# A change to a kernel

A Trainium2 kernel in raw Bass. Each change is traced through the code before it is run; then its result is given, and at the end why.

## The inputs

From the reference program:

~~~python
kernel_name = 'mk_adaln_d1_jaxref_r8_5e7944'
~~~

The reference program's inputs, by name, type and shape:

~~~text
L0_attn_x: float32 [16, 512, 128]
L0_attn_w_qkv: float32 [3072, 128]
L0_attn_w_out: float32 [128, 1024]
L0_ffn_Wqkv: float32 [384, 128]
L0_ffn_bqkv: float32 [384]
L0_ffn_Wo: float32 [128, 128]
L0_ffn_bo: float32 [128]
L0_ffn_g1: float32 [128]
L0_ffn_be1: float32 [128]
L0_ffn_g2: float32 [128]
L0_ffn_be2: float32 [128]
L0_ffn_Wg: float32 [8, 128]
L0_ffn_W1: float32 [8, 128, 512]
L0_ffn_b1: float32 [8, 512]
L0_ffn_W2: float32 [8, 512, 128]
L0_ffn_b2: float32 [8, 128]
L0_c: float32 [16, 128]
L0_wmod: float32 [128, 768]
~~~

## The kernel

This version passes the check below. Parts that the changes do not touch are left out, as marked.

~~~python
from contextlib import ExitStack
import concourse.bass as bass
from concourse import mybir
F32 = mybir.dt.float32
F32R = mybir.dt.float32r
BF = mybir.dt.bfloat16
I32 = mybir.dt.int32
U32 = mybir.dt.uint32
ALU = mybir.AluOpType
ACT = mybir.ActivationFunctionType
AX = mybir.AxisListType
P = 128
NB, T, C = 16, 512, 128
NH, G = 16, 8
NI = NB * G
NT = NB * T // P
# ... lines 17 to 22 stand in the diff
    def __init__(self, eng, sem):
        self.eng, self.sem, self.n, self.todo = eng, sem, 0, []
    def add(self, *ops, waits=(), done=None):
        self.todo.append((ops, waits, done))
    def run(self, k=10 ** 6):
        while self.todo and k:
            ops, waits, done = self.todo.pop(0)
            self.eng.wait_ge(self.sem, self.n)
            for w in waits:
                self.eng.wait_ge(*w)
            for op in ops:
                ins = op()
            if done is not None:
                ins.then_inc(done, 1)
            else:
                ins.then_inc(self.sem, 1)
                self.n += 1
            k -= 1
# ... lines 41 to 49 left out
def center(ch, n, src, dst, st, mv, rs, waits=(), done=None, out_waits=()):
    dve = ch.eng
    ch.add(*each(n, lambda j: dve.bn_stats(st[:, j, :], src[:, j, :])), waits=waits)
    ch.add(*each(n, lambda j: dve.bn_aggr(mv[:, j, :], st[:, j, :])))
    ch.add(lambda: dve.tensor_scalar(rs[:, 2, :], mv[:, :, 1], EPS, None, ALU.add))
    rsqrt(ch, rs[:, 0, :], rs[:, 2, :], rs[:, 1, :])
    ch.add(*each(n, lambda j: dve.tensor_scalar(dst[:, j, :], src[:, j, :], mv[:, j, 0:1], rs[:, 0, j:j + 1],
                                                ALU.subtract, ALU.mult)), waits=out_waits, done=done)
def gates(ch, m, tmp):
    dve, g, sc = ch.eng, m[:, 2 * C:], m[:, C:2 * C]
    ch.add(lambda: dve.tensor_scalar(sc, sc, 1.0, None, ALU.add),
           lambda: dve.tensor_scalar(tmp, g, 0.0, 2.0, ALU.is_ge, ALU.mult))
    ch.add(lambda: dve.tensor_scalar(tmp, tmp, -1.0, None, ALU.add),
           lambda: dve.scalar_tensor_tensor(out=g, in0=g, scalar=-1.0, in1=g, op0=ALU.mult, op1=ALU.max))
    ch.add(lambda: dve.scalar_tensor_tensor(out=g, in0=g, scalar=0.25, in1=tmp, op0=ALU.max, op1=ALU.mult))
# ... lines 65 to 71 stand in the diff
            return ctx.enter_context(nc.sbuf_tensor(name, shape, dt))
        def sem(name):
            return top.enter_context(nc.semaphore(name))
        banks = [top.enter_context(nc.psum_tensor(f"bank{i}", [P, 512], F32)) for i in range(8)]
        ident = sbt(top, "ident", [P, P])
        identb = sbt(top, "identb", [P, P], BF)
# ... lines 78 to 84 left out
        s_pre = sem("s_pre")
# ... lines 86 to 91 left out
        wo = sbt(p1, "wo", [P, G, C])
        mska = sbt(p1, "mska", [P, 2, 2, 160], BF)
        mskt = sbt(p1, "mskt", [P, 2, 160], BF)
        zrow = sbt(p1, "zrow", [P, RW])
        xt = [sbt(p1, f"xt{n}", [P, 4, C]) for n in range(4)]
        hh = sbt(p1, "hh", [P, 4, C])
        st = sbt(p1, "st", [P, 4, 6])
        mv = sbt(p1, "mv", [P, 4, 2])
        rs = sbt(p1, "rs", [P, 4, 4])
# ... lines 101 to 116 left out
        with nc.Block() as blk:
            @blk.sync
            def _(sp):
                sp.dma_start(xt[0][:, :, :], x_d[:, 0:4, :]).then_inc(s_x[0], 16)
                for dst, src in ((ct, "ct"), (wmod, "wmod"), (ident, "ident"), (mf, "masks")):
                    sp.dma_start(dst[:, :], a[src]).then_inc(s_ld, 16)
                sp.dma_start(wf3[:, :], a["wqkv"]).then_inc(s_w3, 16)
                for dst, src in ((cos, "cos"), (sin, "sin"), (b1t, "b1")):
                    sp.dma_start(dst[:, :], a[src]).then_inc(s_lw, 16)
                sp.dma_start(wo[:, :, :], a["wo"]).then_inc(s_lw, 16)
                sp.wait_ge(s_ld, 16 * 4)
                sp.wait_ge(s_lw, 16 * 4)
            @blk.gpsimd
            def _(pool):
                pool.memset(zrow[:, :], 0.0).then_inc(s_z, 1)
                pool.wait_ge(s_z, 1)
                pool.memset(zrow[:, RW - 1:RW].bitcast(I32), OOB).then_inc(s_z, 1)
            @blk.scalar
            def _(act):
                act.wait_ge(s_ld, 16 * 4)
                act.activation(ctw[:, 0, :], ct[:, :], ACT.Exp, scale=-1.0).then_inc(s_e, 1)
                for b in range(NB):
                    act.wait_ge(s_m, b + 1)
                    act.activation(mod[:, b, :], banks[b % 4][:, 0:384], ACT.Copy).then_inc(s_mev, 1)
                act.wait_ge(s_m, NB + 1)
                act.activation(modp[:, :], banks[4][:, 0:384], ACT.Copy).then_inc(s_mev, 1)
# ... lines 143 to 145 left out
            def _(pe):
# ... lines 147 to 152 left out
                pe.matmul(banks[4][:, 0:384], ctb[:, :], wmod[:, 384:768], start=True, stop=True).then_inc(s_m, 1)
            @blk.vector
            def _(dve):
                n = [0]
                def link(ins):
                    n[0] += 1
                    ins.then_inc(s_c, 1)
                    dve.wait_ge(s_c, n[0])
                ch = Chain(dve, s_pr)
                center(ch, 4, xt[0], hh, st, mv, rs, waits=[(s_x[0], 16)], done=s_hh)
# ... lines 163 to 168 left out
                dve.tensor_copy(ctb[:, :].rearrange("p (r b) -> p r b", b=NB),
                                ctw[:, 2:3, :].to_broadcast([P, 8, NB])).then_inc(s_bc, 1)
# ... lines 171 to 225 left out
        LB, LM, LS, LP, LV, LT, LO = 1, 2, 3, 4, 5, 6, 7
        SLOTS = NI + LO
        PJ, SC, OB, ACC = [banks[0], banks[1]], [banks[2], banks[3], banks[4]], [banks[5], banks[6]], banks[7]
        plan = [("xn", 0)]
# ... lines 230 to 264 left out
        with nc.Block() as blk:
            @blk.sync
            def _(sp):
                def x_in(b):
                    sp.dma_start(xt[b % 4][:, :, :], x_d[:, 4 * b:4 * b + 4, :]).then_inc(s_x[b % 4], 16)
                for b in range(1, 4):
                    x_in(b)
                sp.wait_ge(s_z, 2)
                sent = 0
                for i in range(NI + LO):
                    if i < NI:
                        sp.wait_ge(s_rope, 4 * i + 4)
                        if i >= 2:
                            sp.wait_ge(s_add, i - 1)
# ... lines 279 to 286 stand in the diff
                        sp.wait_ge(s_x1, b + 1)
                        sp.dma_start(x1_d.rearrange("(j p) b c -> b p j c", p=P)[b], x1[b % 2][:, :, :])\
                          .then_inc(s_x1d[b % 2], 16)
                        if b + 4 < NB:
# ... lines 291 to 297 stand in the diff
                    kind = w[0]
                    if w in pj_use:
                        n = pj_use[w]
                        bank = PJ[n % 2]
                        if n >= 2:
                            pe.wait_ge(*consumed(pj_list[n - 2]))
                    elif w in sc_use:
                        n = sc_use[w]
                        bank = SC[n % 3]
                        if n >= 3:
                            pe.wait_ge(*consumed(sc_list[n - 3]))
                    if kind == "rope":
# ... lines 310 to 316 left out
                        pe.matmul(bank[:, :], wl[:, o:o + P], x0[:, :], start=False, stop=True).then_inc(s_pj, 1)
                    elif kind == "v":
# ... lines 319 to 323 left out
                        pe.matmul(bank[:, :], x1_, wh[:, o:o + 512], start=False, stop=True).then_inc(s_pj, 1)
# ... lines 325 to 348 left out
                    elif kind == "st":
                        _, i, j = w
                        W = width(j)
# ... lines 352 to 395 left out
            def _(dve):
                n = [0]
                def link(ins):
                    n[0] += 1
                    ins.then_inc(s_c1, 1)
                    dve.wait_ge(s_c1, n[0])
                ch = Chain(dve, s_pr)
                ch.n = first_steps[0]
                def prep(b):
# ... lines 405 to 409 left out
                    if b:
                        center(ch, 4, x, hh, st, mv, rs, waits=[(s_x[b % 4], 16 * (b // 4 + 1))])
# ... lines 412 to 421 left out
                    ch.add(*each(4, lambda j: dve.tensor_scalar(xn[:, j, :], hh[:, j, :], rs[:, 0, j:j + 1], None,
                                                                ALU.mult)),
                           waits=[(s_pj, pj_use[("xn", b - 1)] + 1)] if b else [], done=s_xn)
                def x_low(b):
                    dve.wait_ge(s_xh, b + 1)
                    dve.tensor_tensor(xl[b % 2][:, :], PJ[pj_use[("xn", b)] % 2][:, :], xh[b % 2][:, :].bitcast(F32),
                                      ALU.subtract).then_inc(s_xl, 1)
# ... lines 429 to 432 left out
                for s in range(SLOTS):
                    for j in range(4):
                        i = s - LM
                        if 0 <= i < NI:
                            u = sc_use[("mx", i, j)]
                            dve.wait_ge(s_sc, u + 1)
                            if i >= 2 and j == 0:
                                dve.wait_ge(s_sc, sc_use[("st", i - 2, 3)] + 1)
                            dve.tensor_reduce(mb[i % 2][:, j, :], heads(SC[u % 3]), AX.X, ALU.max).then_inc(s_mx, 1)
# ... lines 442 to 451 left out
                        if 0 <= i < NI and j == 2:
                            dve.wait_ge(s_qh, i + 1)
                            if i >= 3:
                                dve.wait_ge(s_sc, sc_use[("st", i - 3, 3)] + 1)
# ... lines 456 to 461 left out
                        if 0 <= i < NI and j % 2 == 1:
# ... lines 463 to 469 left out
                            dve.tensor_tensor(dst, o[:, :, 0:64], rc[:, jj, :].unsqueeze(2).to_broadcast([P, 4, 64]),
                                              ALU.mult).then_inc(s_nrm, 1)
                        if s < NI and j == 3:
# ... lines 473 to 475 left out
                            dve.tensor_tensor(vl[b % 2][:, jj, 8 * h:8 * h + 8, :],
                                              PJ[pj_use[("v", *key)] % 2][:, :].rearrange("p (h d) -> p h d", h=8),
                                              vh[b % 2][:, jj, 8 * h:8 * h + 8, 0:64], ALU.subtract).then_inc(s_vl, 1)
# ... lines 479 to 484 left out
                        if 0 <= i < NI and i % G == G - 1 and j == 0:
# ... lines 486 to 492 left out
                            dve.tensor_tensor(y, y, xt[b % 4][:, :, :], ALU.add).then_inc(s_x1, 1)
            @blk.gpsimd
            def _(pool):
# ... lines 496 to 505 left out
                for s in range(SLOTS):
                    i = s - LP
                    if 0 <= i < NI:
# ... lines 509 to 512 left out
                        pool.tensor_tensor(pl[i % 2][:, :, :, :].rearrange(f), pt[i % 2][:, :, :, :].rearrange(f),
                                           ph[i % 2][:, :, :, :].rearrange(f), ALU.subtract).then_inc(s_pl, 1)
                    i = s - LB
                    if 0 <= i < NI:
                        pool.wait_ge(s_kh, i + 1)
                        if i >= 3:
                            pool.wait_ge(s_sc, sc_use[("st", i - 3, 3)] + 1)
# ... lines 520 to 531 left out
            def _(act):
# ... lines 533 to 540 left out
                for s in range(SLOTS):
                    for j in range(4):
# ... lines 543 to 561 left out
                        if 0 <= i < NI:
                            u = sc_use[("st", i, j)]
                            W = width(j)
# ... lines 565 to 570 left out
                        if 0 <= i < NI and j == 1:
                            act.wait_ge(s_add, i + 1)
                            if i >= 3:
                                act.wait_ge(s_sc, sc_use[("st", i - 3, 3)] + 1)
# ... lines 575 to 591 left out
        phase2(nc, a, out, top, sbt, sem, banks, x1_d, xs_d,
               (ident, identb, negib, b1t, modp), debug)
def phase2(nc, a, out, top, sbt, sem, banks, x1_d, xs_d, keep, debug):
    ident, identb, negib, b1t, modp = keep
    NQ = NT // 4
# ... lines 597 to 602 stand in the diff
    bc = sbt(p2, "bc", [P, 6, C])
    gg = sbt(p2, "gg", [P, 2, C])
    blk_m = sbt(p2, "blkm", [P, 4 * P], BF)
    xq = [sbt(p2, f"xq{n}", [P, 4, C]) for n in range(2)]
    ht = [sbt(p2, f"ht{n}", [P, 4, C]) for n in range(2)]
    h2 = [sbt(p2, f"h2{n}", [P, 4, C]) for n in range(2)]
# ... lines 609 to 613 left out
    kt = [sbt(p2, f"fkt{n}", [P, 4 * P]) for n in range(2)]
    va = [sbt(p2, f"fva{n}", [P, 4, 4, 33]) for n in range(2)]
    mb = sbt(p2, "fmb", [P, 4, 4], BF)
    pt = [sbt(p2, f"fpt{n}", [P, 4, P]) for n in range(2)]
    rc = sbt(p2, "frc", [P, 2, 8])
    ob = [sbt(p2, f"fob{n}", [P, 4, C]) for n in range(2)]
# ... lines 620 to 625 stand in the diff
    rs = [sbt(p2, f"frs{n}", [P, 3, 4]) for n in range(2)]
    s_l2 = sem("s_l2")
    s_l3 = sem("s_l3")
    s_xq = [sem("s_xq0"), sem("s_xq1")]
    s_i2 = sem("s_i2")
    s_p0 = sem("s_p0")
    s_d1 = sem("s_d1")
    s_h2 = sem("s_h2")
# ... lines 634 to 639 stand in the diff
    s_ke = sem("s_ke")
    s_ve = sem("s_ve")
    s_s2 = sem("s_s2")
    s_mx = sem("s_fmx")
    s_ex = sem("s_fex")
    s_pv = sem("s_fpv")
    s_nr = sem("s_fnr")
    s_oe = sem("s_oe")
    s_u = sem("s_u")
    s_d2 = sem("s_d2")
    s_y = sem("s_y")
    s_ye = sem("s_ye")
    s_le = sem("s_le")
# ... lines 653 to 659 stand in the diff
        for j in range(4):
            if s < NQ:
                plan += {0: [("t1", s)], 1: [("q", s), ("k", s)], 2: [("v", s)], 3: []}[j]
            m = 4 * (s - 1) + j
            for kind, lag in (("mx", 0), ("st", 1), ("pv", 2)):
                if 0 <= m - lag < NTT:
                    plan.append((kind, m - lag))
            if j >= 2 and 0 <= s - 2 < NQ:
                plan.append((("t2", "wo")[j - 2], s - 2))
            if j == 3 and 0 <= s - 4 < NQ:
# ... lines 670 to 680 stand in the diff
    with nc.Block() as blk:
        @blk.sync
        def _(sp):
            for u in range(NQ):
                if u >= 2:
                    sp.wait_ge(s_d1, u - 1)
                    sp.wait_ge(s_c0, u - 1)
                src = x1_d[32 * u:32 * u + 32].rearrange("(k t) b c -> (t b) k c", k=4)
# ... lines 689 to 699 stand in the diff
            def first(u):
                v = h2[u % 2][:, :, :]
                pool.wait_ge(s_d1, u + 1)
                if u >= 2:
                    pool.wait_ge(s_r, r_use[("t1", u - 2)] + 1)
                pool.tensor_tensor(v, ht[u % 2][:, :, :], modp[:, C:2 * C].unsqueeze(1).to_broadcast([P, 4, C]),
                                   ALU.mult).then_inc(s_h2, 1)
                pool.wait_ge(s_h2, 2 * u + 1)
                pool.tensor_tensor(v, v, modp[:, 0:C].unsqueeze(1).to_broadcast([P, 4, C]), ALU.add).then_inc(s_h2, 1)
                pool.wait_ge(s_h2, 2 * u + 2)
                if u >= 5:
                    pool.wait_ge(s_u, u - 4)
                pool.tensor_tensor(hb[u % 5][:, :, :], v, bc[:, 4:5, :].to_broadcast([P, 4, C]), ALU.add)\
                    .then_inc(s_hb, 1)
# ... lines 714 to 720 stand in the diff
                if 0 <= u < NQ:
                    y = rr[:, 4 * u:4 * u + 4, 0:C]
                    pool.wait_ge(s_d2, u + 1)
                    pool.tensor_tensor(y, yt[u % 2][:, :, :], bc[:, 0:1, :].to_broadcast([P, 4, C]), ALU.mult)\
# ... lines 725 to 733 stand in the diff
                if w in r_use:
                    n, bank = r_use[w], ring(w)
                    if n >= 3:
                        o = r_list[n - 3]
                        pe.wait_ge(readers[o[0]], o[1] + 1)
                elif w in s_use:
                    n = s_use[w]
                    bank = SC[n % 3]
                    if n >= 3:
                        o = s_list[n - 3]
                        pe.wait_ge(readers[o[0]], o[1] + 1)
                if kind in ("t1", "t2", "t3"):
                    src = {"t1": lambda j: h2[u % 2][:, j, :], "t2": lambda j: ob[u % 2][:, j, :],
                           "t3": lambda j: rr[:, 4 * u + j, 0:C]}[kind]
                    pe.wait_ge(*{"t1": (s_h2, 2 * u + 2), "t2": (s_nr, 2 * u + 2), "t3": (s_y, 2 * u + 2)}[kind])
                    for j in range(4):
                        ins = pe.transpose(bank[:, j * P:(j + 1) * P], src(j), ident[:, :])
                    ins.then_inc(s_r, 1)
                elif kind in ("q", "k"):
                    pe.wait_ge(s_he, u + 1)
                    o = 0 if kind == "q" else C
                    pe.matmul(bank[:, :], wf[:, o:o + C], hT[u % 2][:, :], start=True, stop=True).then_inc(s_r, 1)
                elif kind in ("v", "wo", "lg"):
                    pe.wait_ge(*{"v": (s_he, u + 1), "wo": (s_oe, u + 1), "lg": (s_ye, u + 1)}[kind])
                    lhs = {"v": hT, "wo": oT, "lg": yT}[kind][u % 2]
                    rhs = {"v": wf[:, 2 * C:], "wo": wfo[:, :], "lg": wg[:, :]}[kind]
                    n = NE if kind == "lg" else C
                    for j in range(4):
# ... lines 762 to 767 stand in the diff
                    pe.wait_ge(s_ke, q + 1)
                    pe.matmul(bank[:, :], identb[:, :], blk_m[:, :], start=True, stop=False, skip_group_check=True)
                    pe.matmul(bank[:, :].rearrange("p (h k) -> p h k", h=4), qb[q % 2][:, t * P:(t + 1) * P],
                              kp[q % 2][:, :, t * P:(t + 1) * P], start=False, stop=True, skip_group_check=True)\
                        .then_inc(s_s2, 1)
                elif kind == "st":
# ... lines 774 to 782 left out
                elif kind == "pv":
                    q, t = divmod(u, 4)
                    pe.wait_ge(s_ex, u + 1)
                    pe.wait_ge(s_ve, q + 1)
                    if q and t % 2 == 0:
                        pe.wait_ge(s_nr, 2 * (q - 1) + t // 2 + 1)
                    for h in range(4):
                        o = (t % 2) * 132 + h * 33
                        ins = pe.matmul(OB[t // 2][:, o:o + 33], pt[u % 2][:, h, :], va[q % 2][:, t, h, :],
                                        start=True, stop=True, skip_group_check=True)
# ... lines 793 to 799 stand in the diff
                if free:
                    act.wait_ge(*free)
                act.activation(dst, ring(w)[:, :], ACT.Copy).then_inc(readers[w[0]], 1)
            for s in range(SLOTS):
                for j in range(4):
                    m = 4 * (s - 1) + j - 1
                    if 0 <= m < NTT:
# ... lines 807 to 810 left out
                        act.activation(pt[m % 2][:, :, :].rearrange("p h k -> p (h k)"), SC[n % 3][:, :], ACT.Exp,
                                       scale=float(1.0 / 32.0 ** 0.5)).then_inc(s_ex, 1)
                    if s < NQ and j == 3:
                        act.wait_ge(s_p0, 2)
                        act.activation(rr[:, 4 * s:4 * s + 4, 2 * C:3 * C], gg[:, 1:2, :].to_broadcast([P, 4, C]),
                                       ACT.Copy).then_inc(s_c1r, 1)
                    if s < NQ and j == 0:
                        evac(("t1", s), hT[s % 2][:, :], (s_r, r_use[("v", s - 2)] + 1) if s >= 2 else None)
                    if s < NQ and j == 1:
                        act.wait_ge(s_r, r_use[("q", s)] + 1)
                        if s >= 2:
                            act.wait_ge(s_s2, s_use[("st", 4 * (s - 2) + 3)] + 1)
                        bank = ring(("q", s))
# ... lines 824 to 826 left out
                        act.activation(qb[s % 2][:, :], bank[:, :], ACT.Identity, bias=fb[:, 0:1]).then_inc(s_qe, 1)
                    if s < NQ and j == 1:
                        act.wait_ge(s_r, r_use[("k", s)] + 1)
                        bank = ring(("k", s))
# ... lines 831 to 833 left out
                        act.activation(kt[s % 2][:, :], bank[:, :], ACT.Identity, bias=fb[:, 1:2]).then_inc(s_ke, 1)
# ... lines 835 to 837 left out
                    if j == 3 and 0 <= s - 4 < NQ:
                        u = s - 4
                        evac(("t3", u), yT[u % 2][:, :], (s_r, r_use[("lg", u - 2)] + 1) if u >= 2 else None)
        @blk.vector
        def _(dve):
            n = [0]
            def link(ins):
# ... lines 845 to 851 stand in the diff
            for t in (*qp, *kp):
                v = t[:, :, :]
                link(dve.memset(v if t in qp else v.bitcast(F32), 0.0))
            for t in va:
# ... lines 856 to 862 stand in the diff
            ch.run()
            def both(k):
# ... lines 865 to 874 stand in the diff
                        dve.wait_ge(s_s2, k + 1)
                        if m >= 4:
                            dve.wait_ge(s_s2, s_use[("st", m - 4)] + 1)
                        dve.tensor_reduce(mb[:, m % 4, :], SC[k % 3][:, :].rearrange("p (h k) -> p h k", h=4),
                                          AX.X, ALU.max).then_inc(s_mx, 1)
                    both(2)
                    if s < NQ and j == 3:
                        dve.wait_ge(s_r, r_use[("v", s)] + 1)
                        if s >= 2:
                            dve.wait_ge(s_pv, 4 * (s - 2) + 4)
                        dve.tensor_tensor(va[s % 2][:, :, :, 0:32],
                                          ring(("v", s))[:, :].rearrange("p (j h d) -> p j h d", j=4, h=4),
                                          bc[:, 5, :].rearrange("p (h d) -> p h d", h=4).unsqueeze(1)
                                          .to_broadcast([P, 4, 4, 32]), ALU.add).then_inc(s_ve, 1)
                    m -= 2
                    if 0 <= m < NTT and m % 2 == 1:
# ... lines 891 to 894 left out
                        if u >= 2:
                            dve.wait_ge(s_r, r_use[("t2", u - 2)] + 1)
                        dve.tensor_tensor(ob[u % 2][:, 2 * half:2 * half + 2, :].rearrange("p t (h d) -> p (t h) d", h=4),
                                          o[:, :, 0:32], rc[:, half, :].unsqueeze(2).to_broadcast([P, 8, 32]),
                                          ALU.mult).then_inc(s_nr, 1)
                    u = s - 3
                    if 0 <= u < NQ and j == 0:
                        dve.wait_ge(s_r, r_use[("wo", u)] + 1)
                        dve.wait_ge(s_hb, u + 1)
                        dve.wait_ge(s_d2, u)
                        dve.tensor_tensor(uu[:, :, :], ring(("wo", u))[:, :].rearrange("p (j c) -> p j c", j=4),
                                          hb[u % 5][:, :, :], ALU.add).then_inc(s_u, 1)
                        dve.wait_ge(s_u, u + 1)
                        center(ch2, 4, uu, yt[u % 2], st[1], mv[1], rs[1],
                               out_waits=[(s_y, 2 * (u - 2) + 1)] if u >= 2 else [], done=s_d2)
                    both(3)
                    u = s - 5
                    if 0 <= u < NQ and j == 0:
                        dve.wait_ge(s_r, r_use[("lg", u)] + 1)
# ... lines 914 to 919 stand in the diff
    p3 = ExitStack()
    w1h = sbt(p3, "w1h", [P, NE * DF], BF)
    w1l = sbt(p3, "w1l", [P, NE * DF], BF)
    w1f = sbt(p3, "w1f", [P, NE * DF])
# ... lines 924 to 939 stand in the diff
    yl = [sbt(p3, f"yl{n}", [P, 2 * P], BF) for n in range(2)]
    hx = [sbt(p3, f"hx{n}", [P, 4, P]) for n in range(3)]
    ux = [sbt(p3, f"ux{n}", [P, 4, C]) for n in range(2)]
    zx = [sbt(p3, f"zx{n}", [P, 4, C]) for n in range(2)]
    ox = [sbt(p3, f"ox{n}", [P, 4, C]) for n in range(2)]
    st = sbt(p3, "xst", [P, 4, 6])
# ... lines 946 to 958 stand in the diff
    s_yl = sem("s_yl")
    s_hm = sem("s_hm")
    s_hx = sem("s_hx")
    s_m2 = sem("s_m2")
# ... lines 963 to 1020 stand in the diff
                    ins = pe.transpose(TY[r % 2][:, h * P:(h + 1) * P], xs[q % NX][:, 2 * k + h, 0:C], ident[:, :])
                ins.then_inc(s_ty, 1)
            def up(t, e):
                r, h = divmod(t, 2)
                pe.wait_ge(s_yl, r + 1)
# ... lines 1026 to 1056 left out
        def _(act):
            act.wait_ge(s_w1, 16)
            act.activation(w1h[:, :], w1f[:, :], ACT.Copy).then_inc(s_w1, 1)
            act.wait_ge(s_te, 1)
# ... lines 1061 to 1066 left out
            for t in range(NS):
# ... lines 1068 to 1073 left out
                for c in range(4):
                    ins = act.activation(hx[t % 3][:, c, :], HB[t % 2][:, c * P:(c + 1) * P], ACT.Relu,
                                         bias=b1t[:, bass.ds(e * 4 + c, 1)])
                ins.then_inc(s_hx, 1)
        @blk.vector
        def _(dve):
            n = [0]
            def link(ins):
# ... lines 1082 to 1123 stand in the diff
            def low(r):
                dve.wait_ge(s_yh, r + 1)
                if r >= 2:
                    dve.wait_ge(s_hm, 2 * (r - 1))
                dve.tensor_tensor(yl[r % 2][:, :], TY[r % 2][:, 0:2 * P], yh[r % 2][:, :], ALU.subtract)\
                    .then_inc(s_yl, 1)
            dve.wait_ge(s_l3, 32)
            dve.wait_ge(s_w1, 17)
            dve.tensor_tensor(w1l[:, :], w1f[:, :], w1h[:, :], ALU.subtract).then_inc(s_w1, 1)
            dve.wait_ge(s_te, 1)
            low(0)
            for s in range(NS + 3):
# ... lines 1136 to 1138 left out
                if t >= 0:
                    q, k = divmod(t, 4)
                    u = ux[q % 2]
                    if k == 0 and q >= 2:
                        dve.wait_ge(s_zx, q - 1)
                    e = dve.value_load(tei[0:1, t:t + 1], min_val=0, max_val=NE - 1)
                    dve.wait_ge(s_m2, t + 1)
                    dve.tensor_tensor(u[:, k, :], MB[k][:, 0:C], b2r[:, bass.ds(e * C, C)],
                                      ALU.add).then_inc(s_b2, 1)
                    if k == 3:
# ... lines 1149 to 1156 stand in the diff
def _tables():
    import numpy as np
    inv = (np.float32(1.0) / np.power(np.float32(10000.0), np.arange(0, 64, 2, dtype=np.float32) / np.float32(64))).astype(np.float32)
    fr = np.outer(np.arange(T, dtype=np.float32), inv).astype(np.float32)
    c, s = np.cos(fr).astype(np.float32).T, np.sin(fr).astype(np.float32).T
    cos = np.concatenate([c, c, c, c], 0)
# ... lines 1163 to 1165 left out
    band = (q <= k) & (k <= q + 32)
    a0 = np.where(band & (k >= 32), np.float32(0), neg)
    a1 = np.where(band, np.float32(0), neg)
    kk, qq = np.arange(P)[:, None], np.arange(160)[None, :]
    t = np.where((qq >= kk) & (qq - kk <= 32), np.float32(0), neg)
    masks = np.concatenate([a0, a0, a1, a1, t, t], 1).astype(np.float32)
# ... lines 1172 to 1184 stand in the diff
    rep = lambda x: np.ascontiguousarray(np.broadcast_to(np.asarray(x).reshape(1, -1), (P, np.asarray(x).size)))
    w = np.asarray(i["L0_attn_w_qkv"])
    o = {"x": np.asarray(i["L0_attn_x"]).reshape(NB * T, C),
         "wqkv": t(w),
         "wo": np.ascontiguousarray(np.asarray(i["L0_attn_w_out"]).reshape(C, G, P).transpose(2, 1, 0)),
         "ct": t(i["L0_c"]), "wmod": np.asarray(i["L0_wmod"]),
# ... lines 1191 to 1213 left out
~~~

## The check

Each version is built for the chip and then run in the instruction-level simulator with its race detector on. The run must end, and the outputs must be finite and agree with the reference within bounds. A version can fail by a data race, a semaphore race, a deadlock, NaN or inf, wrong values, a read of memory that it has not written, or a refusal by the build. The simulator fills memory that was never written with NaN and refuses most reads of bytes that still belong to an earlier tile.

## Change 1, to the kernel above

~~~diff
--- before.py
+++ after.py
@@ -17,6 +17,7 @@
 NE, DF = 8, 512
 NS = NT + NE
 RW = 3 * C + 1
+STR = NB * T + P
 OOB = 1 << 20
 EPS = 1e-5
 class Chain:
@@ -65,7 +66,7 @@
 def program(nc, a, out, debug=None):
     x_d = a["x"].rearrange("(n p) c -> p n c", p=P)
     x1_d = nc.dram_tensor("x1_scratch", [T, NB, C], F32).ap()
-    xs_d = nc.dram_tensor("sorted_scratch", [NS * P, RW], F32).ap()
+    xs_d = nc.dram_tensor("sorted_scratch", [NE * STR + NE * P, RW], F32).ap()
     top = ExitStack()
     with top:
         def sbt(ctx, name, shape, dt=F32):
@@ -279,8 +280,8 @@
                         for k in range(4):
                             d, m = slice(32 * k, 32 * k + 32), slice(32 * (k ^ 1), 32 * (k ^ 1) + 32)
                             sp.dma_start(sw[i % 2][d, :, :], mm[i % 2][m, 1, :, :]).then_inc(s_sw[i % 2], 16)
-                    if sent < NS:
-                        sp.dma_start(xs_d[sent * P:(sent + 1) * P, :], zrow[:, :]).then_inc(s_pre, 16)
+                    if sent < NE:
+                        sp.dma_start(xs_d[NE * STR + sent * P:NE * STR + (sent + 1) * P, :], zrow[:, :]).then_inc(s_pre, 16)
                         sent += 1
                     if i % G == LO and i >= G or i == NI + LO - 1:
                         b = i // G - 1
@@ -291,7 +292,7 @@
                             x_in(b + 4)
                 sp.wait_ge(s_x1d[0], 16 * (NB // 2))
                 sp.wait_ge(s_x1d[1], 16 * (NB // 2))
-                sp.wait_ge(s_pre, 16 * NS)
+                sp.wait_ge(s_pre, 16 * NE)
             @blk.tensor
             def _(pe):
                 for w in plan:
@@ -597,6 +598,13 @@
     rr = sbt(top, "rr", [P, NT, RW])
     lg = sbt(top, "lg", [P, NT, NE])
     rows = sbt(top, "rows", [P, NT], I32)
+    con = sbt(top, "con", [P, 8 * NE + NS])
+    w8 = con[:, 0:4 * NE].rearrange("p (j e) -> p j e", e=NE)
+    ebase = con[:, 4 * NE:8 * NE].rearrange("p (j e) -> p j e", e=NE)
+    steps = con[:, 8 * NE:]
+    carry = sbt(top, "carry", [P, NE])
+    slot = sbt(top, "slot", [P, NT], I32)
+    s_sca = sem("s_sca")
     p2 = ExitStack()
     wfa = sbt(p2, "wfa", [P, 4 * C + NE + 3])
     wf, wfo, wg, fb = wfa[:, 0:3 * C], wfa[:, 3 * C:4 * C], wfa[:, 4 * C:4 * C + NE], wfa[:, 4 * C + NE:]
@@ -620,6 +628,10 @@
     oT = [sbt(p2, f"foT{n}", [P, 4 * P]) for n in range(2)]
     yt = [sbt(p2, f"yt{n}", [P, 4, C]) for n in range(2)]
     uu = sbt(p2, "uu", [P, 4, C])
+    trb = sbt(p2, "trb", [P, 2 * P], BF)
+    oh = sbt(p2, "oh", [P, 2, 4, NE])
+    ohb = sbt(p2, "ohb", [P, 4, NE], BF)
+    t1 = sbt(p2, "t1", [P, 4])
     yT = [sbt(p2, f"yT{n}", [P, 4 * P]) for n in range(2)]
     st = [sbt(p2, f"fst{n}", [P, 4, 6]) for n in range(2)]
     mv = [sbt(p2, f"fmv{n}", [P, 4, 2]) for n in range(2)]
@@ -634,6 +646,10 @@
     s_hb = sem("s_hb")
     s_c0 = sem("s_c0")
     s_c1r = sem("s_c1r")
+    s_oh = sem("s_oh")
+    s_rkd = sem("s_rkd")
+    s_sl = sem("s_sl")
+    s_c3 = sem("s_c3")
     s_r = sem("s_r")
     s_he = sem("s_he")
     s_qe = sem("s_qe")
@@ -653,7 +669,7 @@
     s_c2 = sem("s_c2")
     s_cc = [sem("s_cc0"), sem("s_cc1")]
     RING, SC, OB = banks[0:3], banks[3:6], banks[6:8]
-    SLOTS = NQ + 6
+    SLOTS = NQ + 7
     NTT = 4 * NQ
     plan = []
     for s in range(SLOTS):
@@ -670,11 +686,13 @@
                 plan.append(("t3", s - 4))
             if j == 0 and 0 <= s - 5 < NQ:
                 plan.append(("lg", s - 5))
-    r_list = [w for w in plan if w[0] in ("t1", "q", "k", "v", "t2", "wo", "t3", "lg")]
+            if j == 3 and 0 <= s - 5 < NQ:
+                plan.append(("rk", s - 5))
+    r_list = [w for w in plan if w[0] in ("t1", "q", "k", "v", "t2", "wo", "t3", "lg", "rk")]
     s_list = [w for w in plan if w[0] in ("mx", "st")]
     r_use = {w: n for n, w in enumerate(r_list)}
     s_use = {w: n for n, w in enumerate(s_list)}
-    readers = {"t1": s_he, "q": s_qe, "k": s_ke, "v": s_ve, "t2": s_oe, "wo": s_u, "t3": s_ye, "lg": s_le,
+    readers = {"t1": s_he, "q": s_qe, "k": s_ke, "v": s_ve, "t2": s_oe, "wo": s_u, "t3": s_ye, "lg": s_le, "rk": s_rkd,
                "mx": s_mx, "st": s_ex}
     def ring(w):
         return RING[r_use[w] % 3]
@@ -689,11 +707,12 @@
                 sp.dma_start(xq[u % 2][:, :, :], src).then_inc(s_xq[u % 2], 16)
                 if u == 1:
                     for dst, src in ((bc[:, :, :].rearrange("p a b -> p (a b)"), "bc"),
-                                     (uu[:, :, :].rearrange("p a b -> p (a b)"), "blk"), (wfa, "fw"), (rows, "rows")):
+                                     (uu[:, :, :].rearrange("p a b -> p (a b)"), "blk"), (wfa, "fw"), (rows, "rows"),
+                                     (con, "con"), (oT[0][:, 0:2 * P], "tri")):
                         sp.dma_start(dst[:, :], a[src]).then_inc(s_l2, 16)
         @blk.gpsimd
         def _(pool):
-            pool.wait_ge(s_l2, 16 * 4)
+            pool.wait_ge(s_l2, 16 * 6)
             for n in range(2):
                 pool.tensor_tensor(gg[:, n, :], modp[:, 2 * C:], bc[:, 3 - n, :], ALU.mult).then_inc(s_p0, 1)
             pool.wait_ge(s_p0, 2)
@@ -714,7 +733,7 @@
                 pool.tensor_tensor(rr[:, 4 * u:4 * u + 4, C:2 * C], xq[u % 2][:, :, :],
                                    gg[:, 0:1, :].to_broadcast([P, 4, C]), ALU.add).then_inc(s_c0, 1)
             first(0)
-            for s in range(SLOTS):
+            for s in range(SLOTS + 1):
                 if s + 1 < NQ:
                     first(s + 1)
                 u = s - 4
@@ -725,9 +744,19 @@
                         .then_inc(s_y, 1)
                     pool.wait_ge(s_y, 2 * u + 1)
                     pool.tensor_tensor(y, y, bc[:, 1:2, :].to_broadcast([P, 4, C]), ALU.add).then_inc(s_y, 1)
+                u = s - 7
+                if 0 <= u < NQ:
+                    pool.wait_ge(s_sl, u + 1)
+                    pool.wait_ge(s_y, 2 * u + 2)
+                    pool.wait_ge(s_c0, u + 1)
+                    pool.wait_ge(s_c1r, u + 1)
+                    for n in range(4 * u, 4 * u + 4):
+                        pool.indirect_dma_start(out=xs_d[:, :], out_offset=bass.IndirectOffsetOnAxis(
+                            ap=slot[:, n:n + 1].bitcast(U32), axis=0), in_=rr[:, n, :], in_offset=None,
+                            bounds_check=NE * STR - 1, oob_is_err=False).then_inc(s_sca, 16)
         @blk.tensor
         def _(pe):
-            pe.wait_ge(s_l2, 16 * 4)
+            pe.wait_ge(s_l2, 16 * 6)
             pe.wait_ge(s_i2, 1)
             for w in plan:
                 kind, u = w
@@ -762,6 +791,14 @@
                         ins = pe.matmul(bank[:, j * n:(j + 1) * n], lhs[:, j * P:(j + 1) * P], rhs,
                                         start=True, stop=True)
                     ins.then_inc(s_r, 1)
+                elif kind == "rk":
+                    pe.wait_ge(s_oh, u + 1)
+                    for j in range(5):
+                        o = bank[:, j * NE:(j + 1) * NE]
+                        for i in range(min(j, 3) + 1):
+                            ins = pe.matmul(o, trb[:, 0:P] if i == j else trb[:, P:2 * P], ohb[:, i, :],
+                                            start=(i == 0), stop=(i == min(j, 3)))
+                    ins.then_inc(s_r, 1)
                 elif kind == "mx":
                     q, t = divmod(u, 4)
                     pe.wait_ge(s_qe, q + 1)
@@ -793,7 +830,7 @@
                     ins.then_inc(s_pv, 1)
         @blk.scalar
         def _(act):
-            act.wait_ge(s_l2, 16 * 4)
+            act.wait_ge(s_l2, 16 * 6)
             act.wait_ge(s_i2, 1)
             def evac(w, dst, free=None):
                 act.wait_ge(s_r, r_use[w] + 1)
@@ -845,7 +882,7 @@
                 n[0] += 1
                 ins.then_inc(s_c2, 1)
                 dve.wait_ge(s_c2, n[0])
-            ch, ch2 = Chain(dve, s_cc[0]), Chain(dve, s_cc[1])
+            ch, ch2, ch3 = Chain(dve, s_cc[0]), Chain(dve, s_cc[1]), Chain(dve, s_c3)
             def first(u):
                 center(ch, 4, xq[u % 2], ht[u % 2], st[0], mv[0], rs[0], waits=[(s_xq[u % 2], 16 * (u // 2 + 1))],
                        out_waits=[(s_h2, 2 * (u - 2) + 1)] if u >= 2 else [], done=s_d1)
@@ -856,7 +893,9 @@
                 link(dve.memset(t[:, :, :, 32:33], 1.0))
             first(0)
             ch.run()
-            dve.wait_ge(s_l2, 16 * 4)
+            dve.wait_ge(s_l2, 16 * 6)
+            link(dve.memset(carry[:, :], 0.0))
+            link(dve.tensor_copy(trb[:, :], oT[0][:, 0:2 * P]))
             link(dve.tensor_copy(rr[:, :, 3 * C:RW].bitcast(I32), rows[:, :].unsqueeze(2)))
             dve.tensor_copy(blk_m[:, :], uu[:, :, :].rearrange("p a b -> p (a b)")).then_inc(s_i2, 1)
             first(1)
@@ -865,10 +904,32 @@
                 for _ in range(k):
                     ch.run(1)
                     ch2.run(1)
+                    ch3.run(1)
+            def pick(u):
+                l = lg[:, 4 * u:4 * u + 4, :]
+                a, b = oh[:, 0], oh[:, 1]
+                ch3.add(lambda: dve.tensor_reduce(t1[:, :], l, AX.X, ALU.max), waits=[(s_le, u + 1), (s_sl, u)])
+                ch3.add(lambda: dve.tensor_tensor(b, l, t1[:, :].unsqueeze(2).to_broadcast([P, 4, NE]), ALU.is_ge))
+                ch3.add(lambda: dve.tensor_tensor(b, b, w8, ALU.mult))
+                ch3.add(lambda: dve.tensor_reduce(t1[:, :], b, AX.X, ALU.max))
+                ch3.add(lambda: dve.tensor_tensor(a, w8, t1[:, :].unsqueeze(2).to_broadcast([P, 4, NE]), ALU.is_equal))
+                ch3.add(lambda: dve.tensor_copy(ohb[:, :, :], a), done=s_oh)
+            def place(u):
+                a, b = oh[:, 0], oh[:, 1]
+                k = ring(("rk", u))[:, 0:5 * NE].rearrange("p (j e) -> p j e", e=NE)
+                ch3.add(lambda: dve.tensor_tensor(b, k[:, 0:4, :], carry[:, :].unsqueeze(1).to_broadcast([P, 4, NE]),
+                                                  ALU.add), waits=[(s_r, r_use[("rk", u)] + 1)])
+                ch3.add(lambda: dve.tensor_tensor(b, b, ebase, ALU.add),
+                        lambda: dve.tensor_tensor(carry[:, :], carry[:, :], k[:, 4, :], ALU.add), done=s_rkd)
+                ch3.add(lambda: dve.tensor_tensor(b, b, a, ALU.mult), waits=[(s_rkd, u + 1)])
+                ch3.add(lambda: dve.tensor_reduce(t1[:, :], b, AX.X, ALU.add))
+                ch3.add(lambda: dve.tensor_copy(slot[:, 4 * u:4 * u + 4], t1[:, :]), done=s_sl)
             for s in range(SLOTS):
                 for j in range(4):
                     if j == 0 and s + 2 < NQ:
                         first(s + 2)
+                    if j == 0 and 0 <= s - 6 < NQ:
+                        place(s - 6)
                     m = 4 * (s - 1) + j
                     if 0 <= m < NTT:
                         k = s_use[("mx", m)]
@@ -914,6 +975,7 @@
                         dve.tensor_copy(lg[:, 4 * u:4 * u + 4, :],
                                         ring(("lg", u))[:, 0:4 * NE].rearrange("p (j e) -> p j e", j=4))\
                             .then_inc(s_le, 1)
+                        pick(u)
     p2.close()
     if debug == 2:
         return
@@ -924,16 +986,17 @@
     s_w1 = sem("s_w1")
     w2 = sbt(p3, "w2", [P, NE, 4, C])
     b2r = sbt(p3, "b2r", [P, NE * C])
-    con = sbt(p3, "con", [P, 2 * P + NT * NE + NS])
-    W = NT * NE
-    big = [sbt(p3, f"big{n}", [P, W]) for n in range(4)]
-    ohb = sbt(p3, "ohb", [P, W], BF)
-    trb = sbt(p3, "trb", [P, 2 * P], BF)
-    sm = sbt(p3, "sm", [P, 4, NE])
-    t1 = sbt(p3, "t1", [P, NT])
-    slot = sbt(p3, "slot", [P, NT], I32)
+    big = sbt(p3, "big", [P, NS, NE])
+    zero = sbt(p3, "zero", [P, NE])
+    sm = sbt(p3, "sm", [P, 5, NE])
     te = sbt(p3, "te", [P, NS])
     tei = sbt(p3, "tei", [P, NS], I32)
+    off = sbt(p3, "off", [P, NS])
+    offi = sbt(p3, "offi", [P, NS], I32)
+    padi = sbt(p3, "padi", [P, NE], I32)
+    pad = sbt(p3, "pad", [P, RW])
+    s_pad = sem("s_pad")
+    s_pz = sem("s_pz")
     NX, NF = NT // 4, 4
     xs = [rr[:, 4 * n:4 * n + 4, :] for n in range(NX)]
     yh = [sbt(p3, f"yh{n}", [P, 2 * P], BF) for n in range(2)]
@@ -946,13 +1009,8 @@
     mv = sbt(p3, "xmv", [P, 4, 2])
     rs = sbt(p3, "xrs", [P, 3, 4])
     s_rt = sem("s_rt")
-    s_con = sem("s_con")
     s_ch = sem("s_ch")
-    s_oh = sem("s_oh")
-    s_rk = sem("s_rk")
-    s_sl = sem("s_sl")
     s_te = sem("s_te")
-    s_sca = sem("s_sca")
     s_xs = [sem(f"s_xs{n}") for n in range(NX)]
     s_ty = sem("s_ty")
     s_yh = sem("s_yh")
@@ -963,58 +1021,58 @@
     s_b2 = sem("s_b2")
     s_ux = sem("s_ux")
     s_zx = sem("s_zx")
-    s_ox = sem("s_ox")
     s_fin = [sem(f"s_fin{n}") for n in range(NF)]
     TY, HB, MB = banks[0:2], banks[2:4], banks[4:8]
     NQX = NS // 4
     with nc.Block() as blk:
         @blk.sync
         def _(sp):
-            sp.dma_start(con[:, :], a["con"]).then_inc(s_con, 16)
             sp.dma_start(b2r[:, :], a["b2"]).then_inc(s_l3, 16)
             sp.dma_start(w1f[:, :], a["W1"]).then_inc(s_w1, 16)
             sp.dma_start(w2[:, :, :, :], a["W2"]).then_inc(s_l3, 16)
-            sp.wait_ge(s_sca, 16 * NT)
-            for q in range(NQX):
-                if q >= NX:
-                    sp.wait_ge(s_fin[(q - NX) % NF], 64 * ((q - NX) // NF + 1))
-                sp.dma_start(xs[q % NX][:, :, :], xs_d[512 * q:512 * q + 512].rearrange("(k p) w -> p k w", p=P))\
-                    .then_inc(s_xs[q % NX], 16)
         @blk.gpsimd
         def _(pool):
-            pool.wait_ge(s_sl, 1)
-            for n in range(NT):
+            pool.memset(pad[:, :], 0.0).then_inc(s_pz, 1)
+            pool.wait_ge(s_pz, 1)
+            pool.memset(pad[:, RW - 1:RW].bitcast(I32), OOB).then_inc(s_pz, 1)
+            pool.wait_ge(s_pz, 2)
+            pool.wait_ge(s_pad, 1)
+            for e in range(NE):
                 pool.indirect_dma_start(out=xs_d[:, :], out_offset=bass.IndirectOffsetOnAxis(
-                    ap=slot[:, n:n + 1].bitcast(U32), axis=0), in_=rr[:, n, :], in_offset=None,
-                    bounds_check=NS * P - 1, oob_is_err=False).then_inc(s_sca, 16)
+                    ap=padi[:, e:e + 1].bitcast(U32), axis=0), in_=pad[:, :], in_offset=None,
+                    bounds_check=NE * STR - 1, oob_is_err=False).then_inc(s_sca, 16)
+            pool.wait_ge(s_sca, 16 * (NT + NE))
+            pool.wait_ge(s_te, 1)
+            def gather(q):
+                if q >= NX:
+                    pool.wait_ge(s_fin[(q - NX) % NF], 64 * ((q - NX) // NF + 1))
+                for k in range(4):
+                    t = 4 * q + k
+                    pool.indirect_dma_start(out=xs[q % NX][:, k, :], out_offset=None, in_=xs_d[:, :],
+                                            in_offset=bass.IndirectOffsetOnAxis(
+                                                ap=offi[:, t:t + 1].bitcast(U32), axis=0),
+                                            bounds_check=NE * STR + NE * P - 1, oob_is_err=False)\
+                        .then_inc(s_xs[q % NX], 16)
+            for q in range(3):
+                gather(q)
             for q in range(NQX):
-                x = xs[q % NX]
+                if q + 3 < NQX:
+                    gather(q + 3)
                 pool.wait_ge(s_zx, q + 1)
-                pool.tensor_tensor(zx[q % 2][:, :, :], zx[q % 2][:, :, :], x[:, :, 2 * C:3 * C], ALU.mult)\
-                    .then_inc(s_ox, 1)
-                pool.wait_ge(s_ox, 2 * q + 1)
-                if q >= 2:
-                    pool.wait_ge(s_fin[(q - 2) % NF], 64 * ((q - 2) // NF + 1))
-                pool.tensor_tensor(ox[q % 2][:, :, :], zx[q % 2][:, :, :], x[:, :, C:2 * C], ALU.add).then_inc(s_ox, 1)
-                pool.wait_ge(s_ox, 2 * q + 2)
                 for k in range(4):
                     pool.indirect_dma_start(out=out[:, :], out_offset=bass.IndirectOffsetOnAxis(
-                        ap=x[:, k, 3 * C:RW].bitcast(U32), axis=0), in_=ox[q % 2][:, k, :], in_offset=None,
+                        ap=xs[q % NX][:, k, 3 * C:RW].bitcast(U32), axis=0), in_=ox[q % 2][:, k, :], in_offset=None,
                         bounds_check=NB * T - 1, oob_is_err=False).then_inc(s_fin[q % NF], 16)
             for h in range(NF):
                 pool.wait_ge(s_fin[h], 64 * len(range(h, NQX, NF)))
         @blk.tensor
         def _(pe):
-            pe.wait_ge(s_oh, 1)
-            for n in range(2):
-                pe.matmul(banks[6 + n][:, :], trb[:, n * P:(n + 1) * P], ohb[:, :], start=True, stop=True)\
-                    .then_inc(s_rk, 1)
             pe.wait_ge(s_te, 1)
             pe.wait_ge(s_l3, 32)
             pe.wait_ge(s_w1, 18)
             def turn(r):
                 q, k = divmod(r, 2)
-                pe.wait_ge(s_xs[q % NX], 16 * (q // NX + 1))
+                pe.wait_ge(s_xs[q % NX], 64 * (q // NX + 1))
                 if r >= 2:
                     pe.wait_ge(s_yl, r - 1)
                 for h in range(2):
@@ -1082,42 +1140,24 @@
                 n[0] += 1
                 ins.then_inc(s_rt, 1)
                 dve.wait_ge(s_rt, n[0])
-            def v3(t):
-                return t[:, :].rearrange("p (n e) -> p n e", e=NE)
-            b0, b1, b2, b3 = big
-            w8 = con[:, 2 * P:2 * P + W]
-            steps = con[:, 2 * P + W:]
-            dve.wait_ge(s_con, 16)
-            link(dve.tensor_copy(trb[:, :], con[:, 0:2 * P]))
-            link(dve.tensor_reduce(t1[:, :], lg[:, :, :], AX.X, ALU.max))
-            link(dve.tensor_tensor(v3(b0), lg[:, :, :], t1[:, :].unsqueeze(2).to_broadcast([P, NT, NE]), ALU.is_ge))
-            link(dve.tensor_tensor(b0[:, :], b0[:, :], w8, ALU.mult))
-            link(dve.tensor_reduce(t1[:, :], v3(b0), AX.X, ALU.max))
-            link(dve.tensor_tensor(v3(b0), w8.rearrange("p (n e) -> p n e", e=NE),
-                                   t1[:, :].unsqueeze(2).to_broadcast([P, NT, NE]), ALU.is_equal))
-            dve.tensor_copy(ohb[:, :], b0[:, :]).then_inc(s_oh, 1)
-            link(dve.memset(b3[:, :], 0.0))
-            dve.wait_ge(s_rk, 2)
-            link(dve.tensor_copy(b1[:, :], banks[7][:, :]))
-            for e in range(NE):
-                link(dve.tensor_tensor_scan(b2[:, e:W:NE], b1[:, e:W:NE], b3[:, e:W:NE], 0.0, ALU.add, ALU.add))
-            cnt, end, beg, sz = (sm[:, k, :] for k in range(4))
-            link(dve.tensor_scalar(cnt, b2[:, W - NE:W], 63.5, 1.0 / 128, ALU.add, ALU.mult))
+            cnt, end, d, sz, tmp = (sm[:, k, :] for k in range(5))
+            link(dve.memset(zero[:, :], 0.0))
+            link(dve.scalar_tensor_tensor(out=tmp, in0=carry[:, :], scalar=steps[:, 0:1], in1=ebase[:, 0, :],
+                                          op0=ALU.add, op1=ALU.add))
+            dve.tensor_copy(padi[:, :], tmp).then_inc(s_pad, 1)
+            link(dve.tensor_scalar(cnt, carry[:, :], 63.5, 1.0 / 128, ALU.add, ALU.mult))
             link(dve.tensor_scalar(cnt, cnt, 8388608.0, None, ALU.add))
             link(dve.tensor_scalar(sz, cnt, 8388608.0, None, ALU.subtract))
             link(dve.tensor_scalar(sz, sz, 128.0, None, ALU.mult))
-            link(dve.tensor_tensor_scan(end, sz, b3[:, 0:NE], 0.0, ALU.add, ALU.add))
-            link(dve.tensor_tensor(beg, end, sz, ALU.subtract))
-            link(dve.tensor_tensor(b2[:, :], b2[:, :], b1[:, :], ALU.subtract))
-            link(dve.tensor_tensor(b2[:, :], banks[6][:, :], b2[:, :], ALU.add))
-            link(dve.tensor_tensor(v3(b2), v3(b2), sm[:, 2:3, :].to_broadcast([P, NT, NE]), ALU.add))
-            link(dve.tensor_tensor(b2[:, :], b2[:, :], b0[:, :], ALU.mult))
-            link(dve.tensor_reduce(t1[:, :], v3(b2), AX.X, ALU.add))
-            dve.tensor_copy(slot[:, :], t1[:, :]).then_inc(s_sl, 1)
-            link(dve.memset(te[:, :], 0.0))
-            for e in range(NE):
-                link(dve.scalar_tensor_tensor(out=te[:, :], in0=steps, scalar=end[:, e:e + 1], in1=te[:, :],
-                                              op0=ALU.is_ge, op1=ALU.add))
+            link(dve.tensor_scalar(d, sz, -1.0, float(STR), ALU.mult, ALU.add))
+            link(dve.tensor_tensor_scan(end, sz, zero[:, :], 0.0, ALU.add, ALU.add))
+            link(dve.tensor_tensor(big[:, :, :], steps.unsqueeze(2).to_broadcast([P, NS, NE]),
+                                   sm[:, 1:2, :].to_broadcast([P, NS, NE]), ALU.is_ge))
+            link(dve.tensor_reduce(te[:, :], big[:, :, :], AX.X, ALU.add))
+            link(dve.tensor_tensor(big[:, :, :], big[:, :, :], sm[:, 2:3, :].to_broadcast([P, NS, NE]), ALU.mult))
+            link(dve.tensor_reduce(off[:, :], big[:, :, :], AX.X, ALU.add))
+            link(dve.tensor_tensor(off[:, :], off[:, :], steps, ALU.add))
+            link(dve.tensor_copy(offi[:, :], off[:, :]))
             link(dve.tensor_scalar(te[:, :], te[:, :], float(NE - 1), None, ALU.min))
             dve.tensor_copy(tei[:, :], te[:, :]).then_inc(s_te, 1)
             ch = Chain(dve, s_ch)
@@ -1149,8 +1189,13 @@
                         ch.run()
                         ch.add(lambda u=u, q=q: dve.tensor_tensor(u[:, :, :], u[:, :, :], xs[q % NX][:, :, 0:C], ALU.add),
                                waits=[(s_b2, 4 * q + 4), (s_zx, q)])
-                        center(ch, 4, u, zx[q % 2], st, mv, rs,
-                               out_waits=[(s_ox, 2 * (q - 2) + 2)] if q >= 2 else [], done=s_zx)
+                        x, z, o = xs[q % NX], zx[q % 2], ox[q % 2]
+                        center(ch, 4, u, z, st, mv, rs)
+                        ch.add(lambda x=x, z=z: dve.tensor_tensor(z[:, :, :], z[:, :, :], x[:, :, 2 * C:3 * C],
+                                                                  ALU.mult))
+                        ch.add(lambda x=x, z=z, o=o: dve.tensor_tensor(o[:, :, :], z[:, :, :], x[:, :, C:2 * C],
+                                                                       ALU.add),
+                               waits=[(s_fin[(q - 2) % NF], 64 * ((q - 2) // NF + 1))] if q >= 2 else [], done=s_zx)
                 ch.run(5)
             ch.run()
     p3.close()
@@ -1172,13 +1217,13 @@
     blk = np.where(np.arange(P)[:, None] // NB == np.arange(P)[None, :] // NB, np.float32(0), neg)
     blk = np.tile(blk, (1, 4)).astype(np.float32)
     tri = (np.arange(P)[:, None] < np.arange(P)[None, :]).astype(np.float32)
-    con = np.concatenate([tri, np.ones((P, P), np.float32),
-                          np.tile(8.0 - np.arange(NE, dtype=np.float32), (P, NT)),
-                          np.tile(128.0 * np.arange(NS, dtype=np.float32), (P, 1))], 1)
+    con = np.concatenate([np.tile(8.0 - np.arange(NE, dtype=np.float32), (P, 4)),
+                          np.tile(float(STR) * np.arange(NE, dtype=np.float32), (P, 4)),
+                          128.0 * np.arange(NS)[None, :] + np.arange(P)[:, None]], 1)
     p, n = np.arange(P)[:, None], np.arange(NT)[None, :]
     rows = ((p % NB) * T + 8 * n + p // NB).astype(np.int32)
     return {"cos": cos, "sin": sin, "masks": masks, "blk": blk, "con": con.astype(np.float32),
-            "ident": np.eye(P, dtype=np.float32), "rows": rows}
+            "tri": np.concatenate([tri, np.ones((P, P), np.float32)], 1), "ident": np.eye(P, dtype=np.float32), "rows": rows}
 def _layout(i):
     import numpy as np
     t = lambda x: np.ascontiguousarray(np.asarray(x).T)
~~~

### Trace

1. Hunks, in diff order.
 - `STR = 8320`; `xs_d` grows to `NE*STR + NE*P` = 67584 rows. Phase 1 now zeroes 8 blocks of 128 rows at row 66560 (`s_pre`, 16·8).
 - Phase 2 gains `con`, `carry`, `slot`, `s_sca`, `trb`, `oh`, `ohb`, `t1`, `s_oh`, `s_rkd`, `s_sl`, `s_c3`; `SLOTS = NQ + 7`.
 - Plan gains `("rk", s-5)` at j=3, in `r_list`, on the three banks of `RING`, reader `s_rkd`.
 - `s_l2` waits go to 16·6; `tri` is staged in `oT[0]`.
 - Pool scatters 64 row blocks in phase 2; PE gains `rk` matmuls; VectorE gains chain `ch3` with `pick` and `place`.
 - Phase 3: pad scatters, index gathers into `xs`, `s_xs` wait 64, the gate multiply and add moved to VectorE, `s_ox` removed.
 - Tables: new `con`, new `tri`.

2. Row arithmetic. Expert e's rows start at 8320e. `place` gives rank + `carry` + `ebase`, times the one-hot, so the maximum is 7·8320 + 8191, inside 66560. `padi` = carry + p + 8320e, at most 8192 + 127 = 8319 inside a stripe, so pads never enter the next stripe. For a tile of expert e, `off` = Σ(STR − sz) over passed experts + 128n + p = 8320e + (128n − begin) + p. Past the last expert it is 66560 + (128n + p − total), with total at least 8192 and 128n + p at most 9215, so at most 66560 + 1023: the zeroed block. Every gathered row has a writer. All values stay under 2^24, so fp32 is exact.

3. Rank matmuls. For j=0..3, `o` accumulates `ones` times one-hots i<j plus the strict triangle times one-hot j; j=4 uses `ones` for i=0..3, since `i == j` never holds. Each group finishes before the next starts, so a later `start=True` clearing the bank's bits destroys no open sum (the Trainium skill's PSUM page says bits are cleared, not data). Output is 40 columns of one bank. This closes.

4. Staging. Does `oT[0]` still hold `tri` when `trb` is copied? VectorE waits `s_l2` ≥ 96, copies by `link`, and only afterwards raises `s_i2`; ScalarE, the writer of `oT`, and PE both wait `s_i2` ≥ 1. Closed. `carry` is memset through a `link` before any `place`.

5. Chain `ch3` buffers. `pick(u+1)` is queued after `place(u)`, and its first step waits `(s_sl, u+1)`, so `t1`, `oh` and `ohb` are free; `ohb` was read by `rk(u)`, which `place(u)` awaited through `s_r`. In `place`, step 2 raises `s_rkd` and step 3 waits it. Data hazards close.

6. Phase 3. `s_sca` is awaited only at its full total 16·72 before any gather, so in-flight DMAs sharing it do no harm. `s_fin[h]` for block q+2 is raised only after `s_zx` reached q+3, which follows VectorE's wait on the landing of block q, so blocks of one `s_fin[h]` never overlap. `gather(16)`, issued in trip q=13, waits `s_fin[0]` ≥ 64, raised by block 0. The chain of block q is flushed by `ch.run()` at k=3 of the next block, so the `s_zx` wait at k=0 is met. No cycle here.

7. The ring with one more user. `RING` has three banks; use n waits `readers` of `r_list[n - 3]`. The steady order within slot s, from the plan code, is: j=0 `t1(s)`, `lg(s-5)`; j=1 `q`, `k`; j=2 `v`, `t2(s-2)`; j=3 `wo(s-2)`, `t3(s-4)`, and now `rk(s-5)`. Does inserting `rk` change whom `t1` waits for?
 - Without `rk`, the three uses before `t1(s+1)` are `t2(s-2)`, `wo(s-2)`, `t3(s-4)`: `t1` waits for `t2`, consumed by ScalarE.
 - With `rk`, they are `wo(s-2)`, `t3(s-4)`, `rk(s-5)`: `t1(s+1)` waits for `wo(s-2)`, consumed by VectorE through `s_u`.

8. First trips. Slot 2 ends `v(2)`, `t2(0)`, `wo(0)`: `t1(3)` waits `v(2)`, read by VectorE at s=2, j=3. Slot 3 ends `v(3)`, `t2(1)`, `wo(1)`: `t1(4)` waits `v(3)`, read likewise in slot 3. Slot 4 ends `t2(2)`, `wo(2)`, `t3(0)`: `t1(5)` waits `t2(2)`. Slot 5 is the first with `rk`: it ends `wo(3)`, `t3(1)`, `rk(0)`. So `t1(6)` executes `pe.wait_ge(s_u, 4)`.

9. When is `s_u` raised to 4? VectorE reads `wo(u)` under `u = s - 3`, `j == 0`, so `wo(3)` is read at s=6, j=0. What stands before it in that trip? The order is `first(8)`, `place(0)`, then m = 4·(6−1)+0 = 20 with `k = s_use[("mx", 20)]` and `dve.wait_ge(s_s2, k + 1)`, the reduction, `both(2)`, and only later `dve.tensor_tensor(uu ...).then_inc(s_u, 1)`. The mx wait is direct code, not deferred in a chain.

10. When does PE raise `s_s2` to k+1? PE walks `plan` in order. In slot 6, j=0, `plan += {0: [("t1", s)], ...}` precedes the loop that appends `("mx", m)`. `t1(6)` therefore stands before `mx(20)`. `s_use` numbers only mx and st in plan order, one increment each, so k+1 cannot be reached before `mx(20)` itself issues.

11. Could another increment free it? `s_u` has one increment in the printed code, once per u; at VectorE's wait it stands at 3 (u = 0, 1, 2 at s = 3, 4, 5). Chain `ch2` only waits on or follows it. So PE waits at `t1(6)` for `s_u` ≥ 4, and VectorE waits at `mx(20)` before raising it. ScalarE and Pool raise neither `s_u` nor `s_s2` in the printed code. The cycle closes whatever the timing. In the earlier version `lg`, appended after `mx`, was the use that waited on `wo`, and VectorE had by then passed its mx wait; this is why that one had no cycle.

12. Is `rk(0)` itself reachable before that? `lg(0)` is issued at s=5, j=0; VectorE copies it to `lg` and calls `pick(0)`, whose six steps run in `both` over j=1 and j=2. PE at s=5, j=3 waits `s_oh` ≥ 1 and ring use `t2(3)`, consumed by ScalarE. Nothing there stops the run earlier; if something did, it would still be a wait.

13. Other refusals. Pool's new work touches SBUF and DRAM only. Each new VectorE operation has at most one PSUM operand (`k[:, 0:4]` or `k[:, 4]`). New phase 2 tiles are small, the largest `con` at 544 bytes and `trb` at 512 per partition; the full total cannot be formed from the printed lines.

14. Weighing. Row arithmetic, staging, scatter and gather ordering close. The ring does not: `t1(6)` on PE and the `mx(20)` wait on VectorE wait for each other on every schedule, and phase 3 is never reached. The forecast is a deadlock in phase 2 at slot 6.

Verdict before the run: it deadlocks (chance of passing: 3 in 100).

### Result

The version deadlocked.

~~~text
DeadlockException: Deadlock detected!
simulate(): machine quiescent with 5 timeline(s) still parked — deadlock:
  Core 0: PE waits for DVE, DVE waits for PE.
  Core 0: PE is stuck at I-30957 (EventSemaphore, just before kernel.py:779): s_u (Sem171) is 3 and must be >= 4. DVE I-33754 (TensorTensor, kernel.py:966) would add 1, but comes 16 instructions after I-33732, where DVE is stuck; 12 more instructions would add to it.
  Core 0: DVE is stuck at I-33732 (EventSemaphore, just before kernel.py:939): s_s2 (Sem165) is 39 and must be >= 40. PE I-30966 (Matmult, kernel.py:807) would add 1, but comes 7 instructions after I-30957, where PE is stuck; 88 more instructions would add to it.
  Core 0: ACT is stuck at I-32751 (EventSemaphore, just before kernel.py:848): s_s2 (Sem165) is 39 and must be >= 41. PE I-30966 (Matmult, kernel.py:807) would add 1, but comes 7 instructions after I-30957, where PE is stuck; 88 more instructions would add to it.
  Core 0: SP is stuck at I-29921 (EventSemaphore, just before kernel.py:707): s_d1 (Sem151) is 8 and must be >= 9. DVE I-33845 (TensorScalarPtr, kernel.py:57) would add 1, but comes 69 instructions after I-33732, where DVE is stuck; 7 more instructions would add to it.
  Core 0: PL is stuck at I-30022 (EventSemaphore, just before kernel.py:724): s_d1 (Sem151) is 8 and must be >= 9. DVE I-33845 (TensorScalarPtr, kernel.py:57) would add 1, but comes 69 instructions after I-33732, where DVE is stuck; 7 more instructions would add to it.
~~~

## Trying a fix

Steps 7 to 11: PE's `s_u` 3, needing 4, is `t1(6)` awaiting `wo(3)`; DVE's `s_s2` 39, needing 40, is `mx(20)`. Repair: `t1` must reuse a bank ScalarE frees. Putting `t3` before `wo` does that without moving `rk` or `place`.

~~~diff
--- before.py
+++ after.py
@@ -681,8 +681,8 @@
                 if 0 <= m - lag < NTT:
                     plan.append((kind, m - lag))
+            if j == 3 and 0 <= s - 4 < NQ:
+                plan.append(("t3", s - 4))
             if j >= 2 and 0 <= s - 2 < NQ:
                 plan.append((("t2", "wo")[j - 2], s - 2))
-            if j == 3 and 0 <= s - 4 < NQ:
-                plan.append(("t3", s - 4))
             if j == 0 and 0 <= s - 5 < NQ:
                 plan.append(("lg", s - 5))
~~~

Slots now end `t3`, `wo`, `rk`, so `t1(6)` waits for `t3(1)`, read by ScalarE in slot 5. `lg(1)` waits for `wo(3)` and `q(6)` for `rk(0)`, both after `mx(20)`. The first slots and the tail also close. No space or count changes. The risk is a second fault in the rank matmuls or phase 3, which have not run yet, or a left-out line; passing is likely. Chance of passing: 80 in 100.

The patched version passed the check.

The run confirms that the new order of `t3` and `wo` ends the deadlock and that outputs agree within bounds; the patched version was not run on a chip. The patch cures the fault and keeps the whole change; `wo` now stands behind `t3`'s `s_y` wait, and its own ring wait moves from `k` to `v` of the same slot. "must reuse a bank ScalarE frees" is too strong: `t1(4)` waits for `v(3)`, read by VectorE. "which have not run yet" fails for `rk(0)`, issued before `t1(6)`. The closing of first slots and tail rests partly on left-out lines.

## Why change 1 failed

The deciding rule comes from the code: each `RING` use waits for the reader of the use three places back, and PE and VectorE each meet their waits in program order. Before the change the same `wo` and `mx` lines were harmless, because `t1(6)` waited for `t2(3)`, read by ScalarE; that read is inferred, since its line is left out.

A chip would hang too: the Trainium skill's page on debugging hangs lists unsatisfiable semaphore waits as a cause.

The trace in hindsight. Steps 7 to 11 decided it and hold: `mx(20)` has index 2·20 − 1 = 39 in `s_list`, which gives the awaited 40. Step 10 relied on partly left-out `st` lines for one increment per use; the printed 39 and ScalarE's 41 agree with it. Step 12's claim that nothing stops the run earlier is settled by the first result. Steps 2 and 6, on rows and phase 3, were not fully exercised there, since the stop came in phase 2; the patched version ran through them and passed.

To carry over. When a use is added to a rotating bank ring, recompute for every neighbouring use which reader it now waits for. Then check that this reader does not depend, directly or through other engines, on something PE issues only after that wait.
